# A change to a kernel

A Trainium2 kernel in raw Bass. Each change is traced through the code before it is run; then its result is given, and at the end why.

## The inputs

From the reference program:

~~~python
kernel_name = 'mk_seq_postln_d1_jaxref_r8_44db34'
~~~

The reference program's inputs, by name, type and shape:

~~~text
L0_attn_hidden_states: float32 [2, 1024, 512]
L0_attn_up_w: float32 [128, 512]
L0_attn_gate_w: float32 [128, 512]
L0_attn_local_point: float32 [128]
L0_attn_local_approx_output: float32 [512, 128]
L0_attn_fuse_weight: float32 [512, 128, 6]
L0_attn_discount_factor: float32 [6]
L0_attn_ffn_gate_w: float32 [1248, 512]
L0_attn_ffn_up_w: float32 [1248, 512]
L0_attn_ffn_down_w: float32 [512, 1248]
L0_ffn_c1_w: float32 [16, 512]
L0_ffn_c2_w: float32 [1792, 16]
L0_ffn_w1: float32 [1792, 512]
L0_ffn_w2t: float32 [1792, 512]
~~~

## The kernel

This version passes the check below. Parts that the changes do not touch are left out, as marked.

~~~python
from contextlib import ExitStack, contextmanager
import concourse.bass as bass
from concourse import mybir
F32 = mybir.dt.float32
F16 = mybir.dt.float16
BF16 = mybir.dt.bfloat16
I32 = mybir.dt.int32
U8 = mybir.dt.uint8
ALU = mybir.AluOpType
ACT = mybir.ActivationFunctionType
AX = mybir.AxisListType
ABSMAX = bass.bass_isa.ReduceOp.absmax
P = 128
TOKENS, H, S, G = 2048, 512, 128, 6
F1, F2, RANK, SPARSITY = 1248, 1792, 16, 32
THD, EPS = 2.5, 1e-5
KC = H // P
GT = 512
GROUPS = TOKENS // GT
TPG = GT // P
C1 = -(-F1 // P)
C2 = F2 // P
U1, U2 = C1 // 2, C2 // 2
# ... lines 24 to 27 left out
PB = PICK_COLS // SPARSITY
BPC = P // SPARSITY
W2_SLOT, W1_SLOT = 2 * H, 3 * H
W2_AT = 0
AUX_AT = W2_AT + C2 * W2_SLOT
AUX_WORDS = 2048
W1_AT = AUX_AT + AUX_WORDS
BIG_WORDS = W1_AT + C1 * W1_SLOT
XT_AT = W2_AT
FUSE_AT = XT_AT + 2 * KC * GT
UG_AT = FUSE_AT + (G + 1) * H
TERM_AT = UG_AT + KC * 2 * S
DELTA_AT = TERM_AT + (G + 1) * GT
assert DELTA_AT + 3 * GT <= AUX_AT
TOP = 13
# ... lines 43 to 49 stand in the diff
        self.engine, self.sem, self.base, self.n = engine, sem, 0, 0
    def did(self, instruction):
        instruction.then_inc(self.sem, 1)
        self.n += 1
    def settle(self):
        self.engine.wait_ge(self.sem, self.base + self.n)
    @contextmanager
    def loop(self, start, end, per):
        base, n = self.base, self.n
        with self.engine.Fori(start, end) as i:
            self.base, self.n = base + n + (i - start) * per, 0
            yield i
            assert self.n == per, (self.n, per)
        self.base, self.n = base, n + (end - start) * per
def program(nc, x, x_t, ug_t, point, discount, fuse_t, w1_all, c1_rep, c2_rep, w2_all, consts, out):
    ctx = ExitStack()
    with ctx:
        def sb(name, shape, dt):
            return ctx.enter_context(nc.sbuf_tensor(name, shape, dt))
        def sem(name):
            return ctx.enter_context(nc.semaphore(name))
        big = sb("big", [P, 2 * BIG_WORDS], F16)
        big16, big32 = big[:, :], big[:, :].bitcast(F32)
        rows = sb("rows", [P, GROUPS * TPG, H], F32)
        xs = sb("xs", [P, GROUPS * 2 * KC * GT], F16)
# ... lines 75 to 77 left out
        c1_parts = sb("c1_parts", [P, 2 * KC * P], F16)
# ... lines 79 to 83 left out
        disc_sb = sb("disc_sb", [P, G], F32)
        sc = sb("sc", [P, 64], F32)
# ... lines 86 to 88 left out
        x_part, x_all = sc[:, 0:4], sc[:, 4:8]
        w_part, w_all = sc[:, 8:12], sc[:, 12:16]
        x_exp, x_scale, x_inv = sc[:, 16:20], sc[:, 20:24], sc[:, 24:28]
        w_max, w_exp, w_scale, w_inv = sc[:, 28:30], sc[:, 30:32], sc[:, 32:34], sc[:, 34:36]
        gate_out, up_out, down_out = sc[:, 36:40], sc[:, 40:44], sc[:, 44:48]
        spare, hid_out = sc[:, 48:52], sc[:, 52:53]
        factor = sc[:, 53:53 + G]
# ... lines 96 to 101 left out
        xt = [words(XT_AT + i * KC * GT, KC * GT) for i in range(2)]
        fuse = [words(FUSE_AT + m * H, H) for m in range(G + 1)]
        ug = words(UG_AT, KC * 2 * S)
        term = [words(TERM_AT + m * GT, GT) for m in range(G + 1)]
        delta, keep, delta_keep = [words(DELTA_AT + i * GT, GT) for i in range(3)]
        w1_raw = words(W1_AT - W1_SLOT, C1 * W1_SLOT)
        w2_raw = words(W2_AT + W2_SLOT, C2 * W2_SLOT)
        def w1_part(s, k, part):
            at = 2 * W1_AT + k * 2 * H + part * H
            return lambda a, n: big16[:, bass.ds(s * (2 * W1_SLOT) + (at + a), n)]
        def w2_part(c, k, part):
            at = 2 * W2_AT + k * 2 * H + part * H
            return lambda a, n: big16[:, bass.ds(c * (2 * W2_SLOT) + (at + a), n)]
        def x_part16(g, part, kc, a=0, n=GT):
            return xs[:, bass.ds(g * (2 * KC * GT) + ((part * KC + kc) * GT + a), n)]
        act32 = [work32[:, j * GT:(j + 1) * GT] for j in range(2)]
        def act_part(pair, j, part, a=0, n=GT):
            return work[:, bass.ds((pair % 2) * (4 * GT) + (4 * GT + (2 * j + part) * GT + a), n)]
# ... lines 120 to 122 left out
        c1_raw = xs[:, (GROUPS - 1) * 2 * KC * GT:(GROUPS - 1) * 2 * KC * GT + 2 * KC * P].bitcast(F32)
        a32 = AUX_AT
        x1_part = [big16[:, 2 * a32 + i * H:2 * a32 + (i + 1) * H] for i in range(2)]
        a16 = 2 * (a32 + H)
        z_rest = words(a32 + H, P)
        z_hi = big16[:, a16 + 256:a16 + 384].bitcast(BF16)
        z_mid = big16[:, a16 + 384:a16 + 512].bitcast(BF16)
        z_stack = big16[:, a16 + 512:a16 + 640].bitcast(BF16)
        hit = [big16[:, a16 + 640 + i * PICK_COLS:a16 + 640 + (i + 1) * PICK_COLS] for i in range(2)]
        rank = [big16[:, a16 + 1536 + i * PICK_COLS:a16 + 1536 + (i + 1) * PICK_COLS] for i in range(2)]
        block_max = [words(a32 + H + 1216 + i * 16, PB) for i in range(2)]
        lower16 = words(a32 + H + 1248, P // 2).bitcast(BF16)
        assert a32 + H + 1248 + P // 2 <= W1_AT
        mask_at = 2 * (W1_AT + 5 * W1_SLOT)
        mask = big16[:, mask_at:mask_at + TPG * 2 * P].bitcast(BF16)
        def bank(name):
            return ctx.enter_context(nc.psum_tensor(name, [P, 512], F32))
# ... lines 140 to 146 stand in the diff
        w2_in = [sem("w2_in0"), sem("w2_in1")]
        out_done = sem("out_done")
        u_ready, delta_pre_ready, taylor_ready = sem("u_ready"), sem("delta_pre_ready"), sem("taylor_ready")
        gate_ready, up_ready, down_ready = sem("gate_ready"), sem("up_ready"), sem("down_ready")
        x1t_ready, z_ready, score_ready = sem("x1t_ready"), sem("z_ready"), sem("score_ready")
        hid_ready, sparse_ready = sem("hid_ready"), sem("sparse_ready")
        factor_ready, fuse_scaled, u_copied, xhi_ready = sem("factor_ready"), sem("fuse_scaled"), sem("u_copied"), sem("xhi_ready")
        silu_ready, act_hi = sem("silu_ready"), sem("act_hi")
        w1_hi, w2_hi = sem("w1_hi"), sem("w2_hi")
        x1_hi, x1t_copied, c1_hi = sem("x1_hi"), sem("x1t_copied"), sem("c1_hi")
        act_lo, max_ready = sem("act_lo"), sem("max_ready")
        vstep = sem("vstep")
        delta_ready, terms_ready, banks_added = sem("delta_ready"), sem("terms_ready"), sem("banks_added")
        max_part, x_scaled, w_scaled, xlo_ready = sem("max_part"), sem("x_scaled"), sem("w_scaled"), sem("xlo_ready")
        w1_lo, w2_lo, swiglu_ready = sem("w1_lo"), sem("w2_lo"), sem("swiglu_ready")
# ... lines 162 to 168 stand in the diff
        act_passed, vector_passed, tensor_passed = sem("act_passed"), sem("vector_passed"), sem("tensor_passed")
        def apart(engine, passed):
            engine.sem_inc(passed, 1)
# ... lines 172 to 185 stand in the diff
            load_xt(1)
            load_rows(0)
            sp.dma_start(c2_raw, c2_rep).then_inc(c2_in, 16)
            half = C1 // 2 * W1_SLOT
            for i in range(2):
                sp.dma_start(w1_raw[:, i * half:(i + 1) * half], w1_all[:, i * half:(i + 1) * half]).then_inc(w1_in[i], 16)
                load_rows(1 + i)
                g = 2 + i
                sp.wait_ge(delta_pre_ready, g - 1)
                sp.wait_ge(xlo_ready, g - 1)
                load_xt(g)
            load_rows(3)
            sp.wait_ge(taylor_ready, GROUPS * TPG)
            sp.wait_ge(xlo_ready, GROUPS)
            sp.wait_ge(w1_lo, 3 * C1)
            half = C2 // 2 * W2_SLOT
            for i in range(2):
                sp.dma_start(w2_raw[:, i * half:(i + 1) * half], w2_all[:, i * half:(i + 1) * half]).then_inc(w2_in[i], 16)
            for g in range(GROUPS - 1):
                sp.wait_ge(rows_out, TPG * (g + 1))
                sp.dma_start(out[g * GT:(g + 1) * GT, :].rearrange("(t p) m -> p t m", p=P),
                             rows[:, g * TPG:(g + 1) * TPG, :]).then_inc(out_done, 16)
            for t in range(TPG):
                tile = (GROUPS - 1) * TPG + t
                sp.wait_ge(rows_out, tile + 1)
                sp.dma_start(out[tile * P:(tile + 1) * P, :], rows[:, tile, :]).then_inc(out_done, 16)
            sp.wait_ge(out_done, 16 * (GROUPS - 1 + TPG))
        @block.tensor
        def _(pe):
            def split_product(dst, weights, g, stop=True):
                apart(pe, tensor_passed)
                for kc in range(KC):
                    for wp, xp in ((0, 0), (0, 1), (1, 0)):
                        mm = nc.tensor.matmul(dst[:, :], weights(wp)(kc * P, P), x_part16(g, xp, kc),
                                              start=(kc == 0 and wp == xp), stop=(stop and kc == KC - 1 and wp == 1))
                return mm
            def second_product(pair, j, weights, first, last, done=None, free=None):
                for t in range(TPG):
                    if free is not None:
                        pe.wait_ge(banks_added, free(t))
                    if t == 0 or free is not None:
                        apart(pe, tensor_passed)
                    for ap, wp in ((0, 0), (0, 1), (1, 0)):
                        mm = nc.tensor.matmul(acc[t][:, :], act_part(pair, j, ap, t * P, P), weights(wp)(0, H),
# ... lines 230 to 258 stand in the diff
                for part in range(2):
                    for kc in range(KC):
                        mm = nc.tensor.transpose(dst[:, :].bitcast(F16)[:, part * H + kc * P:part * H + (kc + 1) * P],
                                                 x1_part[part][:, kc * P:(kc + 1) * P], ident16[:, :])
                mm.then_inc(x1t_ready, 1)
            def z_product(tile, g, t, dst, free):
                pe.wait_ge(score_used, free)
                pe.wait_ge(x1t_copied, tile + 1)
                for kc in range(KC):
                    for wp, xp in ((0, 0), (0, 1), (1, 0)):
                        mm = nc.tensor.matmul(dst[:, 0:P], c1_parts[:, (wp * KC + kc) * P:(wp * KC + kc + 1) * P],
                                              x_part16(g, xp, kc, t * P, P),
                                              start=(kc == 0 and wp == xp), stop=(kc == KC - 1 and wp == 1))
                mm.then_inc(z_ready, 1)
            def scores(tile, k, dst):
                pe.wait_ge(z_stacked, tile + 1)
                nc.tensor.matmul(dst[:, 0:PICK_COLS], z_stack, c2_stack[:, k * PICK_COLS:(k + 1) * PICK_COLS],
                                 start=True, stop=True).then_inc(score_ready, 1)
            def unit1(g, u, tile=None, start=False):
                for j in range(2):
                    n = g * C1 + u * 2 + j
                    s = (C1 - 1 - j) - u * 2
                    if not (start and j == 0):
                        pe.wait_ge(silu_ready, n)
                    split_product(pa, lambda part: w1_part(s, 0, part), g).then_inc(gate_ready, 1)
                    if tile is not None:
# ... lines 285 to 289 left out
                    split_product(pb, lambda part: w1_part(s, 1, part), g).then_inc(up_ready, 1)
                    if tile is not None:
# ... lines 292 to 294 left out
            def down(g, u, kind, tile=None):
                before = g * U1 + u - 1
                for j in range(2):
                    m = before * 2 + j
                    slot = (C1 - 1 - j) - (u - 1) * 2 if kind != "last" else 1 - j
                    pe.wait_ge(act_lo, m + 1)
                    first, last = kind == "first" and j == 0, kind == "last" and j == 1
                    second_product(before, j, lambda part: w1_part(slot, 2, part), first, last,
                                   done=down_ready if last else None,
                                   free=(lambda t: added(1, g - 1, t)) if first else None)
                    if tile is not None:
# ... lines 306 to 312 left out
            pe.wait_ge(banks_added, added(0, GROUPS - 1, TPG - 1))
            pe.wait_ge(w1_lo, 3 * 2)
            pe.wait_ge(u_copied, GROUPS)
            pe.wait_ge(delta_ready, GROUPS)
            unit1(0, 0, start=True)
            pe.wait_ge(w1_lo, 3 * C1)
            def group1(g, picks):
# ... lines 320 to 322 left out
                with pe.Fori(2, U1) as u:
# ... lines 324 to 328 left out
            with pe.Fori(1, GROUPS - 1) as g:
# ... lines 330 to 333 left out
            def second2(g, u, kind, after_first):
                before = g * U2 + u - 1
                for j in range(2):
                    c = (u - 1) * 2 + j if kind != "last" else C2 - 2 + j
                    pe.wait_ge(act_lo, N1 + before * 2 + j + 1)
                    first, last = kind == "first" and j == 0, kind == "last" and j == 1
                    second_product(before + GROUPS * U1, j, lambda part: w2_part(c, 1, part), first, last,
                                   done=sparse_ready if last else None,
# ... lines 342 to 344 left out
            def hidden(dst, c, g, unit, j):
                apart(pe, tensor_passed)
                split_product(dst, lambda part: w2_part(c, 0, part), g, stop=False)
                if j == 0:
                    pe.wait_ge(mask_ready, unit + 1)
                for t in range(TPG):
                    mm = nc.tensor.matmul(dst[:, t * P:(t + 1) * P], mask[:, (t * 2 + j) * P:(t * 2 + j + 1) * P],
                                          lower16, start=False, stop=(t == TPG - 1))
                mm.then_inc(hid_ready, 1)
            def unit2(g, u, after_first, after_hidden, after_third, kind, start=False, by_tile=False):
                for j, dst in enumerate((pa, pb)):
                    n = g * C2 + u * 2 + j
                    if not start:
                        pe.wait_ge(act_hi, N1 + n - 1)
                    hidden(dst, u * 2 + j, g, g * U2 + u, j)
                    (after_first, after_hidden)[j]()
                if kind == "phase 1":
                    before = GROUPS * U1 - 1
                    for j in range(2):
                        pe.wait_ge(act_lo, before * 2 + j + 1)
                        second_product(before, j, lambda part: w1_part(1 - j, 2, part), False, j == 1,
                                       done=down_ready if j else None)
# ... lines 367 to 370 left out
            pe.wait_ge(w2_lo, 2 * C2 + 2)
# ... lines 372 to 388 left out
            with pe.Fori(0, 2) as g:
# ... lines 390 to 401 left out
            for g in (2, 3):
                unit2(g, 1, none, none, none, "first")
                with pe.Fori(2, U2) as u:
# ... lines 405 to 409 left out
            for t in range(TPG):
                for j in range(2):
                    for ap, wp in ((0, 0), (0, 1), (1, 0)):
                        mm = nc.tensor.matmul(acc[t][:, :], act_part(before + GROUPS * U1, j, ap, t * P, P),
                                              w2_part(C2 - 2 + j, 1, wp)(0, H), start=False, stop=(j == 1 and ap == 1))
                mm.then_inc(sparse_ready, 1)
        @block.scalar
        def _(act):
            act.wait_ge(small_in, 16 * 4)
            act.activation(factor, disc_sb[:, :], ACT.Exp, scale=-1.0).then_inc(factor_ready, 1)
            act.wait_ge(fuse_in, 16)
            act.wait_ge(factor_ready, 1)
            for m in range(1, G + 1):
                act.activation(fuse[m], fuse[m], ACT.Copy, scale=factor[:, m - 1:m]).then_inc(fuse_scaled, 1)
            def x_hi(g, i):
# ... lines 425 to 430 stand in the diff
                x_hi(g, g % 2)
# ... lines 432 to 445 stand in the diff
                    n = g * C1 + u * 2 + j
                    act.wait_ge(gate_ready, n + 1)
                    if not start:
                        act.wait_ge(act_lo, n - 1)
# ... lines 450 to 466 stand in the diff
                act.activation(x1_part[0], rows[:, bass.ds(tile, 1), :].rearrange("p a m -> p (a m)"), ACT.Copy,
                               scale=X1_SCALE).then_inc(x1_hi, 1)
            def x1t_copy(g, t, src):
                act.wait_ge(x1t_ready, g * TPG + (t + 1))
                apart(act, act_passed)
                dst = xs[:, bass.ds(g * (2 * KC * GT), 2 * KC * GT)].rearrange("p (k t) -> p k t", k=2 * KC)
                act.activation(dst[:, :, bass.ds(t * P, P)], src[:, :].bitcast(F16).rearrange("p (k t) -> p k t", k=2 * KC),
                               ACT.Copy).then_inc(x1t_copied, 1)
            def w2_high(c0, c1):
                act.wait_ge(w_scaled, 2)
                with act.Fori(c0, c1) as c:
                    for k in range(2):
                        act.wait_ge(w2_lo, c * 2 + (k + 1))
                        apart(act, act_passed)
                        act.activation(w2_part(c, k, 0)(0, H), big32[:, bass.ds(c * W2_SLOT + (W2_AT + W2_SLOT + k * H), H)],
                                       ACT.Copy, scale=w_scale[:, 1:2]).then_inc(w2_hi, 1)
# ... lines 483 to 495 stand in the diff
                    act.wait_ge(hid_ready, n + 1)
                    act.wait_ge(act_lo, N1 + n - 1)
                    apart(act, act_passed)
                    act.activation(act32[j], (pa, pb)[j][:, :], ACT.Relu, scale=HID_SCALE)
                    act.activation(act_part(GROUPS * U1 + g * U2 + u, j, 0), (pa, pb)[j][:, :], ACT.Relu,
                                   scale=HID_SCALE).then_inc(act_hi, 1)
                if t is not None:
                    x1_high(t + (GROUPS - 1) * TPG)
                    x1t_copy(GROUPS - 1, t, pick_a)
            with act.Fori(0, 2) as g:
                hidden(g, 0)
                for i in range(2):
                    hidden(g, 3 * i + 1, g * 2 + i)
                    hidden(g, 3 * i + 2)
                    hidden(g, 3 * i + 3)
            with act.Fori(2, GROUPS) as g:
                with act.Fori(0, U2) as u:
                    hidden(g, u)
        @block.gpsimd
        def _(pool):
            def reduce_max(i):
                what, col = MAX_ORDER[i]
                part, whole = {"x": (x_part, x_all), "w": (w_part, w_all), "c1": (c1_part, c1_all)}[what]
                pool.wait_ge(max_part, i + 1)
                nc.gpsimd.partition_all_reduce(whole[:, col:col + 1], part[:, col:col + 1], P, ABSMAX).then_inc(max_ready, 1)
# ... lines 521 to 525 left out
            with pool.Fori(0, 3) as u:
# ... lines 527 to 529 left out
            with pool.Fori(3, GROUPS * (U1 + U2)) as u:
# ... lines 531 to 533 left out
        def _(dve):
# ... lines 535 to 537 left out
            dve.sem_inc(banks_added, TPG)
            dve.sem_inc(score_used, PICKS)
            dve.sem_inc(w2_lo, 2)
            def power_scales(m, e, s, inv, signal):
                m, e, s, inv = (a.bitcast(I32) for a in (m, e, s, inv))
                step(v.tensor_scalar(e, m, 0x7F800000, None, ALU.bitwise_and))
                settle()
                step(v.tensor_scalar(e, e, float((127 - 40) << 23), float((127 + 40) << 23), ALU.max, ALU.min))
                settle()
                step(v.tensor_scalar(inv, e, float(-(TOP << 23)), None, ALU.add))
                v.tensor_scalar(s, e, -1.0, float((254 + TOP) << 23), ALU.mult, ALU.add).then_inc(signal, 1)
            def take_tile(tile, t, scalar):
                r = rows[:, bass.ds(tile, 1), :].rearrange("p a m -> p (a m)")
                v.scalar_tensor_tensor(out=r, in0=acc[t][:, :], scalar=scalar, in1=r,
                                       op0=ALU.mult, op1=ALU.add).then_inc(banks_added, 1)
            dve.wait_ge(small_in, 16 * 4)
            step(v.tensor_copy(ident16[:, :], ident32))
            step(v.tensor_copy(rev16[:, :], const_sb[:, 6:6 + SPARSITY]))
            def stack_c2():
                dve.wait_ge(c2_in, 16)
# ... lines 558 to 566 left out
                    if i < 2:
                        step(v.tensor_tensor(c2_raw, c2_raw, c2_round, ALU.subtract))
                        settle()
                dve.wait_ge(c2_stacked, 1)
            def weights_max(i, src, halves, col):
                dve.wait_ge(halves[i], 16)
                half = src.shape[1] // 2
                v.tensor_reduce(w_part[:, col:col + 1], src[:, i * half:(i + 1) * half], axis=AX.X, op=ALU.max,
                                apply_absolute_value=True).then_inc(max_part, 1)
            def w1_low(d0, d1):
                for d in range(d0, d1):
                    s = C1 - 1 - d
                    for k in range(3):
                        dve.wait_ge(w1_hi, 3 * d + k + 1)
                        v.scalar_tensor_tensor(out=w1_part(s, k, 1)(0, H), in0=w1_raw[:, s * W1_SLOT + k * H:s * W1_SLOT + (k + 1) * H],
# ... lines 582 to 587 stand in the diff
                dve.wait_ge(w_scaled, 1)
                settle()
                step(v.tensor_scalar(gate_out, x_inv, w_inv[:, 0:1], None, ALU.mult))
                step(v.tensor_scalar(up_out, x_scale, w_scale[:, 0:1], 2.0 ** -59, ALU.mult, ALU.mult))
                settle()
                step(v.scalar_tensor_tensor(out=spare, in0=gate_out, scalar=2.0 ** 59, in1=gate_out, op0=ALU.mult, op1=ALU.mult))
                settle()
                step(v.tensor_scalar(down_out, spare, w_inv[:, 0:1], None, ALU.mult))
# ... lines 596 to 608 stand in the diff
                step(v.scalar_tensor_tensor(out=keep, in0=delta, scalar=-THD, in1=delta, op0=ALU.is_ge, op1=ALU.mult))
                settle()
                step(v.scalar_tensor_tensor(out=delta_keep, in0=delta, scalar=THD, in1=keep, op0=ALU.is_le, op1=ALU.mult))
                for m in range(2, G + 1):
                    dve.wait_ge(terms_ready, g * G + m - 1)
# ... lines 614 to 619 stand in the diff
                v.scalar_tensor_tensor(out=lo, in0=xt[i], scalar=x_scale[:, g:g + 1], in1=hi,
                                       op0=ALU.mult, op1=ALU.subtract).then_inc(xlo_ready, 1)
                if g == 0:
                    v.tensor_reduce(c1_part, c1_raw, axis=AX.X, op=ALU.max, apply_absolute_value=True).then_inc(max_part, 1)
                    dve.wait_ge(max_ready, 2)
                    power_scales(c1_all, c1_exp, c1_scale, c1_inv, c1_scaled)
                    dve.wait_ge(c1_hi, 1)
                    v.scalar_tensor_tensor(out=c1_parts[:, KC * P:2 * KC * P], in0=c1_raw, scalar=c1_scale,
# ... lines 628 to 644 stand in the diff
                n = g * C1 + u * 2 + j
                dve.wait_ge(up_ready, n + 1)
                dve.wait_ge(silu_ready, n + 1)
                v.scalar_tensor_tensor(out=act32[j], in0=pb[:, :], scalar=up_out[:, bass.ds(g, 1)], in1=act32[j],
                                       op0=ALU.mult, op1=ALU.mult).then_inc(swiglu_ready, 1)
            def row(g, t):
                return rows[:, bass.ds(g * TPG + t, 1), :].rearrange("p a m -> p (a m)")
            def take(g, ready, scalar, tiles=range(TPG)):
                for t in tiles:
                    dve.wait_ge(ready, g * TPG + (t + 1))
                    take_tile(g * TPG + t, t, scalar)
            def moments(g, phase, tiles=range(TPG)):
                for t in tiles:
                    dve.wait_ge(banks_added, added(phase, g, t))
                    apart(dve, vector_passed)
                    step(v.bn_stats(stats[:, t, :], row(g, t)))
                settle()
                apart(dve, vector_passed)
                for t in tiles:
                    step(v.bn_aggr(mv[:, t, :], stats[:, t, :]))
            def normalise(g, signal, tiles=range(TPG)):
                at = slice(tiles[0], tiles[-1] + 1)
                ve_, y_, ya_ = ve[:, at], y[:, at], ya[:, at]
                settle()
                step(v.tensor_scalar(ve_, mv[:, at, 1], EPS, None, ALU.add))
                settle()
                step(v.tensor_scalar(ya_.bitcast(I32), ve_.bitcast(I32), 1, None, ALU.logical_shift_right))
                settle()
                step(v.tensor_scalar(y_.bitcast(I32), ya_.bitcast(I32), -1.0, float(0x5F3759DF), ALU.mult, ALU.add))
                settle()
                for _ in range(NEWTON):
                    step(v.scalar_tensor_tensor(out=ya_, in0=y_, scalar=-0.5, in1=y_, op0=ALU.mult, op1=ALU.mult))
                    settle()
                    step(v.tensor_tensor(ya_, ya_, ve_, ALU.mult))
                    settle()
                    step(v.scalar_tensor_tensor(out=y_, in0=ya_, scalar=1.5, in1=y_, op0=ALU.add, op1=ALU.mult))
                    settle()
                for t in tiles:
                    v.tensor_scalar(row(g, t), row(g, t), mv[:, t, 0:1], y[:, t:t + 1],
                                    ALU.subtract, ALU.mult).then_inc(signal, 1)
# ... lines 685 to 723 left out
            def w2_low(c0, c1):
                dve.wait_ge(w_scaled, 2)
                with dve.Fori(c0, c1) as c:
                    for k in range(2):
                        dve.wait_ge(w2_hi, c * 2 + (k + 1))
                        v.scalar_tensor_tensor(out=w2_part(c, k, 1)(0, H), in0=big32[:, bass.ds(c * W2_SLOT + (W2_AT + W2_SLOT + k * H), H)],
                                               scalar=w_scale[:, 1:2], in1=w2_part(c, k, 0)(0, H),
                                               op0=ALU.mult, op1=ALU.subtract).then_inc(w2_lo, 1)
            for u in range(3):
                for j in range(2):
                    swiglu(0, u, j)
                    if u:
                        i = 2 * (u - 1) + j
                        dve.wait_ge(w2_in[u - 1], 16)
                        quarter = C2 * W2_SLOT // 4
                        step(v.tensor_reduce(x_part[:, i:i + 1], w2_raw[:, i * quarter:(i + 1) * quarter], axis=AX.X,
                                             op=ALU.max, apply_absolute_value=True))
            settle()
            v.tensor_reduce(w_part[:, 2:3], x_part, axis=AX.X, op=ALU.max).then_inc(max_part, 1)
            dve.wait_ge(max_ready, len(MAX_ORDER))
            power_scales(w_all[:, 2:3], w_exp[:, 1:2], w_scale[:, 1:2], w_inv[:, 1:2], w_scaled)
# ... lines 745 to 757 stand in the diff
                swiglu(g, u, 0)
                pick(tile, 1, pick_b)
                if nxt is not None:
                    x1_low(nxt)
                pick(tile, 2, pick_a)
                swiglu(g, u, 1)
                pick(tile, 3, pick_b)
            TILE_STEPS = Z_STEPS + PICKS * PICK_STEPS
            def group1(g):
                moments(g - 1, 1)
                swiglu(g, 1, 0)
                normalise(g - 1, x1_ready)
                swiglu(g, 1, 1)
# ... lines 771 to 778 stand in the diff
                unit1(g + 1, 0, g * TPG - 1)
                take(g, down_ready, down_out[:, bass.ds(g, 1)])
            group1(GROUPS - 1)
            def make_mask(g, u):
                if not (isinstance(g, int) and isinstance(u, int) and g == u == 0):
                    dve.wait_ge(hid_ready, (g * U2 + u) * 2)
                shape = [P, TPG, 2 * BPC, SPARSITY]
                v.tensor_tensor(mask.rearrange("p (t b j) -> p t b j", t=TPG, b=2 * BPC),
                                rev16[:, :].unsqueeze(1).unsqueeze(1).broadcast_to(shape),
                                winner[:, bass.ds(g * TPG, TPG), bass.ds(u * (2 * BPC), 2 * BPC)].unsqueeze(3).broadcast_to(shape),
                                ALU.not_equal).then_inc(mask_ready, 1)
            tile = (GROUPS - 1) * TPG - 1
            settle()
            dve.wait_ge(up_ready, N1)
            make_mask(0, 0)
# ... lines 794 to 796 left out
            take(GROUPS - 1, down_ready, down_out[:, GROUPS - 1:GROUPS])
            def picked_units(g, norm):
# ... lines 799 to 814 left out
                take(g, sparse_ready, hid_out)
            def norm_phase1():
                moments(GROUPS - 1, 1)
                normalise(GROUPS - 1, x1_ready)
            def norm_phase2(g):
                moments(g, 2)
                normalise(g, rows_out)
            picked_units(0, norm_phase1)
            picked_units(1, lambda: norm_phase2(0))
            settle()
            for g in (2, 3):
                make_mask(g, 1)
                norm_phase2(g - 1)
                with dve.Fori(2, U2) as u:
                    make_mask(g, u)
# ... lines 830 to 839 stand in the diff
    c = np.zeros((P, CONST_COLS), np.float32)
    for p in range(P):
        piece = p // RANK
        c[p, piece // 3] = 1
        c[p, 3 + piece % 3] = 1
    c[:, 6:6 + SPARSITY] = np.arange(SPARSITY, 0, -1)
    c[:, 6 + SPARSITY:] = np.eye(P)
    return c
def kernel(L0_attn_hidden_states, L0_attn_up_w, L0_attn_gate_w, L0_attn_local_point, L0_attn_local_approx_output,
           L0_attn_fuse_weight, L0_attn_discount_factor, L0_attn_ffn_gate_w, L0_attn_ffn_up_w, L0_attn_ffn_down_w,
           L0_ffn_c1_w, L0_ffn_c2_w, L0_ffn_w1, L0_ffn_w2t):
    import numpy as np
    import concourse.bacc as bacc
    from concourse import mybir as _mybir
    from concourse.bass_utils import run_bass_kernel_spmd
    a = np.asarray
    X = a(L0_attn_hidden_states).reshape(TOKENS, H)
    def chunks_first(w):
        return w.reshape(-1, P, KC, P).transpose(3, 0, 2, 1)
    def padded(w, axis):
        pad = [(0, 0), (0, 0)]
        pad[axis] = (0, C1 * P - F1)
        return np.pad(w, pad)
    gate, up = (chunks_first(padded(a(w), 0)).reshape(P, C1, H) for w in (L0_attn_ffn_gate_w, L0_attn_ffn_up_w))
    down = padded(a(L0_attn_ffn_down_w), 1).T.reshape(C1, P, H).transpose(1, 0, 2)
    w1 = chunks_first(a(L0_ffn_w1)).reshape(P, C2, H)
    w2 = a(L0_ffn_w2t).reshape(C2, P, H).transpose(1, 0, 2)
    fuse = np.concatenate([a(L0_attn_local_approx_output)[:, :, None], a(L0_attn_fuse_weight)], axis=2)
    ug = np.concatenate([a(L0_attn_up_w), a(L0_attn_gate_w)], axis=0)
    arrays = {
        "x": X,
        "x_t": X.T.reshape(KC, P, TOKENS).transpose(1, 0, 2),
        "ug_t": ug.T.reshape(KC, P, 2 * S).transpose(1, 0, 2).reshape(P, -1),
        "point": a(L0_attn_local_point).reshape(S, 1),
        "discount": np.tile(a(L0_attn_discount_factor).reshape(1, G), (P, 1)),
        "fuse_t": fuse.transpose(1, 2, 0).reshape(S, -1),
        "w1_all": np.stack([gate, up, down], axis=2).reshape(P, -1),
        "c1_rep": np.tile(a(L0_ffn_c1_w).T.reshape(KC, P, RANK).transpose(1, 0, 2), (1, 1, COPIES)).reshape(P, -1),
# ... lines 878 to 884 left out
    args.append(nc.dram_tensor("out_0", (TOKENS, H), F32, kind="ExternalOutput").ap())
# ... lines 886 to 888 left out
~~~

## The check

Each version is built for the chip and then run in the instruction-level simulator with its race detector on. The run must end, and the outputs must be finite and agree with the reference within bounds. A version can fail by a data race, a semaphore race, a deadlock, NaN or inf, wrong values, a read of memory that it has not written, or a refusal by the build. The simulator fills memory that was never written with NaN and refuses most reads of bytes that still belong to an earlier tile.

## Change 1, to the kernel above

~~~diff
--- before.py
+++ after.py
@@ -43,7 +43,7 @@
 X1_SCALE = 2.0 ** 9
 HID_SCALE = 2.0 ** -17
 CONST_COLS = 6 + SPARSITY + P
-MAX_ORDER = [("x", 0), ("c1", 0), ("x", 1), ("x", 2), ("w", 0), ("w", 1), ("x", 3), ("w", 2)]
+MAX_ORDER = [("x", 0), ("c1", 0), ("x", 1), ("w", 0), ("x", 2), ("w", 1), ("x", 3), ("w", 2)]
 LOWER = 2.0 ** 34
 class Steps:
     def __init__(self, engine, sem):
@@ -140,7 +140,8 @@
         pa, pb, pick_a, pick_b = bank("pa"), bank("pb"), bank("pick_a"), bank("pick_b")
         acc = [bank(f"acc{t}") for t in range(TPG)]
         pick_bank = [pick_a, pick_b]
-        ug_in, fuse_in, small_in, c2_in = sem("ug_in"), sem("fuse_in"), sem("small_in"), sem("c2_in")
+        fuse_in, small_in, c2_in = sem("fuse_in"), sem("small_in"), sem("c2_in")
+        first_in = [sem(f"first_in{kc}") for kc in range(KC)]
         xt_in = [sem("xt_in0"), sem("xt_in1")]
         rows_in = [sem(f"rows_in{g}") for g in range(GROUPS)]
         w1_in = [sem("w1_in0"), sem("w1_in1")]
@@ -162,7 +163,8 @@
         x1_ready, x1_lo, z_stacked, score_used = sem("x1_ready"), sem("x1_lo"), sem("z_stacked"), sem("score_used")
         c1_scaled, c1_lo = sem("c1_scaled"), sem("c1_lo")
         c2_stacked, mask_ready, rows_out = sem("c2_stacked"), sem("mask_ready"), sem("rows_out")
-        W2_FIRST = 2
+        W2_UNIT, W2_FIRST = 5, 2
+        W1_EARLY = 3
         N1 = GROUPS * C1
         def added(phase, g, t):
             return TPG * (1 + GROUPS * phase) + TPG * g + (t + 1)
@@ -172,14 +174,15 @@
         block = ctx.enter_context(nc.Block())
         @block.sync
         def _(sp):
-            sp.dma_start(ug, ug_t).then_inc(ug_in, 16)
+            for kc in range(KC):
+                sp.dma_start(ug[:, kc * 2 * S:(kc + 1) * 2 * S], ug_t[:, kc * 2 * S:(kc + 1) * 2 * S]).then_inc(first_in[kc], 16)
+                sp.dma_start(xt[0][:, kc * GT:(kc + 1) * GT], x_t[:, kc, 0:GT]).then_inc(first_in[kc], 16)
             def load_xt(g):
                 sp.dma_start(xt[g % 2].rearrange("p (k t) -> p k t", k=KC),
                              x_t[:, :, g * GT:(g + 1) * GT]).then_inc(xt_in[g % 2], 16)
             def load_rows(g):
                 sp.dma_start(rows[:, g * TPG:(g + 1) * TPG, :],
                              x[g * GT:(g + 1) * GT, :].rearrange("(t p) m -> p t m", p=P)).then_inc(rows_in[g], 16)
-            load_xt(0)
             for dst, src in ((point_sb[:, :], point), (disc_sb[:, :], discount), (const_sb[:, :], consts), (c1_raw, c1_rep)):
                 sp.dma_start(dst, src).then_inc(small_in, 16)
             sp.dma_start(words(FUSE_AT, (G + 1) * H), fuse_t).then_inc(fuse_in, 16)
@@ -230,29 +233,31 @@
                                               start=(first and ap == wp), stop=(last and ap == 1))
                     if done is not None:
                         mm.then_inc(done, 1)
-            pe.wait_ge(ug_in, 16)
             ug_v = ug.rearrange("p (k s) -> p k s", k=KC)
-            with pe.Fori(0, GROUPS // 2) as h:
-                for i in range(2):
-                    g = h * 2 + i
-                    pe.wait_ge(xt_in[i], h * 16 + 16)
-                    for dst, col, done in ((pa, 0, u_ready), (pb, S, delta_pre_ready)):
-                        for kc in range(KC):
-                            mm = nc.tensor.matmul(dst[:, :], ug_v[:, kc, col:col + S], xt[i][:, kc * GT:(kc + 1) * GT],
-                                                  start=(kc == 0), stop=(kc == KC - 1))
-                        mm.then_inc(done, 1)
-                    for m in range(G + 1):
-                        if m == 0:
-                            pe.wait_ge(u_copied, g + 1)
-                            pe.wait_ge(fuse_scaled, G)
-                            pe.wait_ge(banks_added, g * TPG + TPG)
-                        else:
-                            pe.wait_ge(terms_ready, g * G + m)
-                        for t in range(TPG):
-                            mm = nc.tensor.matmul(acc[t][:, :], term[m][:, t * P:(t + 1) * P], fuse[m],
-                                                  start=(m == 0), stop=(m == G))
-                            if m == G:
-                                mm.then_inc(taylor_ready, 1)
+            def phase0(g, i):
+                for dst, col, done in ((pa, 0, u_ready), (pb, S, delta_pre_ready)):
+                    for kc in range(KC):
+                        if g == 0 and col == 0:
+                            pe.wait_ge(first_in[kc], 32)
+                        mm = nc.tensor.matmul(dst[:, :], ug_v[:, kc, col:col + S], xt[i][:, kc * GT:(kc + 1) * GT],
+                                              start=(kc == 0), stop=(kc == KC - 1))
+                    mm.then_inc(done, 1)
+                for m in range(G + 1):
+                    if m == 0:
+                        pe.wait_ge(u_copied, g + 1)
+                        pe.wait_ge(fuse_scaled, G)
+                        pe.wait_ge(banks_added, g * TPG + TPG)
+                    else:
+                        pe.wait_ge(terms_ready, g * G + m)
+                    for t in range(TPG):
+                        mm = nc.tensor.matmul(acc[t][:, :], term[m][:, t * P:(t + 1) * P], fuse[m],
+                                              start=(m == 0), stop=(m == G))
+                        if m == G:
+                            mm.then_inc(taylor_ready, 1)
+            for g in range(GROUPS):
+                if g:
+                    pe.wait_ge(xt_in[g % 2], (g + 1) // 2 * 16)
+                phase0(g, g % 2)
             def transposes(tile, dst, free):
                 pe.wait_ge(x1_lo, tile + 1)
                 pe.wait_ge(score_used, free)
@@ -425,6 +430,14 @@
                 act.wait_ge(x_scaled, g + 1)
                 act.activation(xs[:, bass.ds(g * (2 * KC * GT), KC * GT)], xt[i], ACT.Copy,
                                scale=x_scale[:, bass.ds(g, 1)]).then_inc(xhi_ready, 1)
+            def w1_high(d0, d1):
+                for d in range(d0, d1):
+                    s = C1 - 1 - d
+                    for k in range(3):
+                        if d:
+                            act.wait_ge(w1_lo, 3 * (d - 1) + k + 1)
+                        act.activation(w1_part(s, k, 0)(0, H), w1_raw[:, s * W1_SLOT + k * H:s * W1_SLOT + (k + 1) * H],
+                                       ACT.Copy, scale=w_scale[:, 0:1]).then_inc(w1_hi, 1)
             for g in range(GROUPS):
                 act.wait_ge(u_ready, g + 1)
                 act.activation(term[0], pa[:, :], ACT.Copy).then_inc(u_copied, 1)
@@ -432,14 +445,10 @@
                 if g == 0:
                     act.wait_ge(c1_scaled, 1)
                     act.activation(c1_parts[:, 0:KC * P], c1_raw, ACT.Copy, scale=c1_scale).then_inc(c1_hi, 1)
-            act.wait_ge(w_scaled, 1)
-            for d in range(C1):
-                s = C1 - 1 - d
-                for k in range(3):
-                    if d:
-                        act.wait_ge(w1_lo, 3 * (d - 1) + k + 1)
-                    act.activation(w1_part(s, k, 0)(0, H), w1_raw[:, s * W1_SLOT + k * H:s * W1_SLOT + (k + 1) * H],
-                                   ACT.Copy, scale=w_scale[:, 0:1]).then_inc(w1_hi, 1)
+                if g == 2:
+                    act.wait_ge(w_scaled, 1)
+                    w1_high(0, W1_EARLY)
+            w1_high(W1_EARLY, C1)
             def swiglu(g, u, start=False, tile=None, weights=None):
                 pair = g * U1 + u
                 for j in range(2):
@@ -450,17 +459,19 @@
                     apart(act, act_passed)
                     act.activation(act32[j], pa[:, :], ACT.Silu, scale=gate_out[:, bass.ds(g, 1)]).then_inc(silu_ready, 1)
                     if weights is not None and j == 1:
-                        w2_high(weights, weights + W2_FIRST)
+                        w2_high(weights + 1, weights + 2)
                     act.wait_ge(swiglu_ready, n + 1)
                     apart(act, act_passed)
                     act.activation(act_part(pair, j, 0), act32[j], ACT.Copy).then_inc(act_hi, 1)
+                    if weights is not None and j == 0:
+                        w2_high(weights, weights + 1)
                     if tile is not None:
                         if j == 0:
                             x1_high(tile)
                         else:
                             x1t_copy(g - 1, u - 1, pick_a)
                 if weights is not None:
-                    w2_high(weights + W2_FIRST, weights + C2 // 2)
+                    w2_high(weights + W2_FIRST, min(weights + W2_UNIT, C2))
             def x1_high(tile):
                 act.wait_ge(x1_ready, tile + 1)
                 apart(act, act_passed)
@@ -483,13 +494,15 @@
             swiglu(0, 0, start=True)
             with act.Fori(1, 3) as u:
                 swiglu(0, u)
-            for u in (3, 4):
-                swiglu(0, u, weights=(u - 3) * (C2 // 2))
+            for i in range(3):
+                swiglu((3 + i) // U1, (3 + i) % U1, weights=i * W2_UNIT)
             act.wait_ge(w2_lo, 2 * C2 + 2)
-            with act.Fori(1, GROUPS) as g:
-                swiglu(g, 0)
+            with act.Fori(1, GROUPS - 1) as g:
                 with act.Fori(1, U1) as u:
                     swiglu(g, u, tile=g * TPG + u - (TPG + 1))
+                swiglu(g + 1, 0)
+            with act.Fori(1, U1) as u:
+                swiglu(GROUPS - 1, u, tile=u + (GROUPS - 1) * TPG - (TPG + 1))
             def hidden(g, u, t=None):
                 for j in range(2):
                     n = g * C2 + u * 2 + j
@@ -582,6 +595,7 @@
                                                scalar=w_scale[:, 0:1], in1=w1_part(s, k, 0)(0, H),
                                                op0=ALU.mult, op1=ALU.subtract).then_inc(w1_lo, 1)
             def scale_phase1():
+                dve.wait_ge(max_ready, MAX_ORDER.index(("w", 1)) + 1)
                 step(v.tensor_tensor(w_max[:, 0:1], w_all[:, 0:1], w_all[:, 1:2], ALU.max))
                 settle()
                 power_scales(w_max[:, 0:1], w_exp[:, 0:1], w_scale[:, 0:1], w_inv[:, 0:1], w_scaled)
@@ -596,13 +610,15 @@
                 settle()
             for g in range(GROUPS):
                 i = g % 2
-                dve.wait_ge(xt_in[i], 16 * (g // 2 + 1))
+                if g == 0:
+                    for kc in range(KC):
+                        dve.wait_ge(first_in[kc], 32)
+                else:
+                    dve.wait_ge(xt_in[i], 16 * ((g + 1) // 2))
                 v.tensor_reduce(x_part[:, g:g + 1], xt[i], axis=AX.X, op=ALU.max,
                                 apply_absolute_value=True).then_inc(max_part, 1)
                 dve.wait_ge(delta_pre_ready, g + 1)
                 v.tensor_scalar(delta, pb[:, :], point_sb[:, 0:1], None, ALU.subtract).then_inc(delta_ready, 1)
-                dve.wait_ge(max_ready, MAX_ORDER.index(("x", g)) + 1)
-                power_scales(x_all[:, g:g + 1], x_exp[:, g:g + 1], x_scale[:, g:g + 1], x_inv[:, g:g + 1], x_scaled)
                 dve.wait_ge(delta_ready, g + 1)
                 dve.wait_ge(u_copied, g + 1)
                 v.tensor_tensor(term[1], term[0], delta, ALU.mult).then_inc(terms_ready, 1)
@@ -614,6 +630,9 @@
                     if m == 5:
                         settle()
                     v.tensor_tensor(term[m], term[m - 1], delta_keep if m == 5 else delta, ALU.mult).then_inc(terms_ready, 1)
+                    if m == 3:
+                        dve.wait_ge(max_ready, MAX_ORDER.index(("x", g)) + 1)
+                        power_scales(x_all[:, g:g + 1], x_exp[:, g:g + 1], x_scale[:, g:g + 1], x_inv[:, g:g + 1], x_scaled)
                 dve.wait_ge(xhi_ready, g + 1)
                 lo = xs[:, ((g * 2 + 1) * KC) * GT:((g * 2 + 2) * KC) * GT]
                 hi = xs[:, (g * 2 * KC) * GT:((g * 2 + 1) * KC) * GT]
@@ -628,17 +647,18 @@
                                            in1=c1_parts[:, 0:KC * P], op0=ALU.mult, op1=ALU.subtract).then_inc(c1_lo, 1)
                 if g == 1:
                     stack_c2()
+                    weights_max(0, w1_raw, w1_in, 0)
                 if g == 2:
-                    for half in range(2):
-                        weights_max(half, w1_raw, w1_in, half)
+                    weights_max(1, w1_raw, w1_in, 1)
+                    scale_phase1()
+                    w1_low(0, W1_EARLY)
                 if g == 3:
-                    scale_phase1()
-                    w1_low(0, 6)
+                    w1_low(W1_EARLY, C1 - 1)
                 dve.wait_ge(rows_in[g], 16)
                 for t in range(TPG):
                     dve.wait_ge(taylor_ready, g * TPG + t + 1)
                     take_tile(g * TPG + t, t, 1.0)
-            w1_low(6, C1)
+            w1_low(C1 - 1, C1)
             dve.wait_ge(w1_lo, 3 * C1)
             step(v.tensor_scalar(lower16, ident32, -LOWER, None, ALU.mult))
             def swiglu(g, u, j):
@@ -745,13 +765,12 @@
             settle()
             step(v.scalar_tensor_tensor(out=hid_out, in0=w_inv[:, 1:2], scalar=2.0 ** 8, in1=w_inv[:, 1:2],
                                         op0=ALU.mult, op1=ALU.mult))
-            for u in (3, 4):
-                c = (u - 3) * (C2 // 2)
-                swiglu(0, u, 0)
+            for i in range(3):
+                g, u, c = (3 + i) // U1, (3 + i) % U1, i * W2_UNIT
+                swiglu(g, u, 0)
                 w2_low(c, c + W2_FIRST)
-                swiglu(0, u, 1)
-                w2_low(c + W2_FIRST, c + C2 // 2)
-            dve.wait_ge(w2_lo, 2 * C2 + 2)
+                swiglu(g, u, 1)
+                w2_low(c + W2_FIRST, min(c + W2_UNIT, C2))
             def unit1(g, u, tile, nxt=None):
                 stack_z(tile, pick_b)
                 pick(tile, 0, pick_a)
@@ -771,8 +790,7 @@
                 x1_low(g * TPG - TPG)
                 with steps.loop(2, U1, TILE_STEPS) as u:
                     unit1(g, u, (g - 1) * TPG + (u - 2), (g - 1) * TPG + (u - 1))
-            for j in range(2):
-                swiglu(1, 0, j)
+            dve.wait_ge(w2_lo, 2 * C2 + 2)
             take(0, down_ready, down_out[:, 0:1])
             with steps.loop(1, GROUPS - 1, NORM_STEPS + TPG * TILE_STEPS) as g:
                 group1(g)
@@ -830,10 +848,10 @@
                 if g == 2:
                     make_mask(3, 0)
                     take(2, sparse_ready, hid_out)
-            for tiles in (range(0, 2), range(2, TPG)):
-                take(3, sparse_ready, hid_out, tiles)
-                moments(3, 2, tiles)
-                normalise(3, rows_out, tiles)
+            for t in range(TPG):
+                take(3, sparse_ready, hid_out, [t])
+                moments(3, 2, [t])
+            normalise(3, rows_out)
 INPUTS = ["x", "x_t", "ug_t", "point", "discount", "fuse_t", "w1_all", "c1_rep", "c2_rep", "w2_all", "consts"]
 def constants():
     import numpy as np
~~~

### Trace

1. The diff, hunk by hunk.
   - `MAX_ORDER` swaps ("x", 2) and ("w", 0).
   - `ug_in` is replaced by `first_in[0..3]`. The `ug` and first `xt` loads are split per kc, and `load_xt(0)` is gone.
   - New constants are `W2_UNIT = 5` and `W1_EARLY = 3`.
   - The PE Taylor phase becomes a Python loop over `phase0(g, i)`, touching pa, pb and acc.
   - ACT gets `w1_high(d0, d1)`, called with (0, 3) at g == 2 and (3, 10) after the loop.
   - ACT `swiglu` moves the `w2_high` calls, and the unit loops are re-cut.
   - `scale_phase1` gains a `max_ready` wait and moves from g == 3 to g == 2.
   - DVE `power_scales` for x moves behind term m == 3. `weights_max` is split over g == 1 and g == 2, and `w1_low` is re-cut.
   - DVE runs swiglu plus w2 work in three units, and the `w2_lo` wait moves.
   - The tail takes group 3 tile by tile, then makes one `normalise`.

2. First loads. Each `first_in[kc]` receives two DMAs of 16, and both readers wait for 32, the full sum, so no partial count can satisfy them. On PE the wait stands before each kc matmul of column 0. The `delta_pre` product comes later on the same engine, so every piece has been waited for. DVE waits for all four before `tensor_reduce(x_part[:, 0:1], xt[0])`. The four [P, 256] and [P, 512] pieces cover `ug` and `xt[0]` completely.

3. xt waits. `xt_in[1]` reaches 16 from load 1 and 32 from load 3, while `xt_in[0]` reaches 16 from load 2. PE uses `(g + 1) // 2 * 16`, which gives 16, 16, 32 for g = 1, 2, 3. DVE uses the same numbers. SP issues load 2 after `delta_pre_ready` 1 and `xlo_ready` 1, so `xt[0]` has no remaining readers. The counts agree.

4. Order of maxima. DVE increments `max_part` for x0, c1 (g 0), x1, w0 (g 1), x2, w1 (g 2), x3 (g 3), w2 (later). The new `MAX_ORDER` is exactly x0, c1, x1, w0, x2, w1, x3, w2. The c1 wait on `max_ready` 2 still holds. In `scale_phase1`, index of ("w", 1) plus 1 is 6, already incremented at g == 2. The Pool calls are in left-out lines, but `reduce_max(i)` waits for i + 1.

5. Deadlock between ACT and DVE over w1? At g = 2 ACT does `x_hi(2)`, waits `w_scaled` 1, then runs `w1_high(0, 3)`. DVE finishes `xlo` 2, runs `scale_phase1`, then `w1_low(0, 3)`. Tile d of ACT needs `w1_lo` 3(d-1)+k+1, which DVE gives after `w1_hi` 3(d-1)+k+1. ACT then handles g = 3 and continues with d = 3..9, while DVE has d = 3..8 in g == 3 and d = 9 after it. ACT needs `w1_lo` up to 27 for d = 9, which is available at the end of d = 8. No cycle forms here.

6. Do early w1 writes hit raw data? Part slot s lies at `W1_AT + s * W1_SLOT`, the raw bytes of slot s + 1. Slot 9 writes past the raw end, and slot 8 writes over raw 9 only after `w1_lo` for d = 0. The maxima over both halves precede `w_scaled`. That overlap closes.

7. `scale_phase1` moved one group earlier, so which values does its body read? After `power_scales(w_max...)` it runs:
   `step(v.tensor_scalar(gate_out, x_inv, w_inv[:, 0:1], None, ALU.mult))`
   `step(v.tensor_scalar(up_out, x_scale, w_scale[:, 0:1], 2.0 ** -59, ALU.mult, ALU.mult))`
   Here `x_inv` is `sc[:, 24:28]` and `x_scale` is `sc[:, 20:24]`, both four columns wide. The writer is `power_scales(x_all[:, g:g + 1], ..., x_scale[:, g:g + 1], x_inv[:, g:g + 1], x_scaled)`, one column per g.

8. By trips: g = 0 writes columns 20 and 24, g = 1 writes 21 and 25, g = 2 writes 22 and 26 (at m == 3, before the call). Columns 23 and 27 are written in trip g = 3. Before the change the call stood in `if g == 3`, after that trip's `power_scales`. Now it runs in trip g = 2 and reads 23 and 27 unwritten.

9. Could something else fill them? The printed writers of `sc` in 20:28 are the scale slices, and x_part (0:4) and w_part (8:12) do not overlap 20:28. The later w `power_scales` writes `w_exp`, `w_scale` and `w_inv` only. Lines 535 to 537 are left out; between them `v`, `step` and `settle` must be bound, and no printed line clears `sc`. If something did clear it, group 3 would still get a wrong scale of zero.

10. Is the result rebuilt later? No second `scale_phase1` call and no other write to `gate_out`, `up_out`, `down_out` appears. Columns 39, 43 and 47 thus hold NaN from the simulator's fill. ACT reads `gate_out[:, bass.ds(g, 1)]` for Silu at g = 3, and DVE reads `down_out[:, GROUPS - 1:GROUPS]` in `take`, so rows of group 3 become NaN. `spare` and `down_out` inherit it already in trip 2.

11. Moved x `power_scales`: `lo` reads `x_scale[:, g:g + 1]` after `xhi_ready` g + 1, which ACT gives only after `x_scaled` g + 1. That read is ordered.

12. The w2 units: i = 0, 1, 2 gives (g, u) = (0, 3), (0, 4), (1, 0) with c = 0, 5, 10. ACT covers c, c + 1, then c + 2 to c + 4, and the last ends at min(15, 14) = 14. DVE covers 0..4, 5..9, 10..13. ACT emits w2 chunk c + 1 after silu j = 1, before waiting for `swiglu_ready` j = 1, and DVE needs both chunks before that swiglu, so neither blocks the other. The final `w2_lo` is 2 + 28 = 30 = `2 * C2 + 2`.

13. ACT's loops give (1, 1..4), (2, 0), (2, 1..4), (3, 0), (3, 1..4), matching the former sequence. In the tail, `[t]` serves `tiles[0]`, `moments` waits `banks_added`, and `normalise(3, rows_out)` settles first and increments four times in tile order, so the SP waits 13..16 are met.

14. Ranking. The only fault found is certain on every schedule: the early `scale_phase1` multiplies the not yet written column 3 of `x_inv` and `x_scale`. With the fill being NaN, it should surface as NaN in `gate_out`, then in the outputs of group 3. The same event can be named as a read of unwritten memory, the second choice. The forecast is NaN on the way, at that `tensor_scalar`.

Verdict before the run: it produces NaN or inf (chance of passing: 3 in 100).

### Result

The version read memory that it had not written, or went out of bounds.

~~~text
RuntimeError: Attempt to read data for sbuf tensor sc (id: 18) accessed memory that's partially uninitialized
~~~

## Trying a fix

Steps 7 and 8 found it. The message's `sc` is the tensor behind `x_inv` and `x_scale`; its "partially uninitialized" part is columns 27 and 23, which `scale_phase1` reads in trip 2. The `w_scaled` half must stay early; the products need trip 3's scales.

~~~diff
--- before.py
+++ after.py
@@ -601,4 +601,5 @@
                 power_scales(w_max[:, 0:1], w_exp[:, 0:1], w_scale[:, 0:1], w_inv[:, 0:1], w_scaled)
                 dve.wait_ge(w_scaled, 1)
+            def outputs_phase1():
                 settle()
                 step(v.tensor_scalar(gate_out, x_inv, w_inv[:, 0:1], None, ALU.mult))
@@ -654,4 +655,5 @@
                     w1_low(0, W1_EARLY)
                 if g == 3:
+                    outputs_phase1()
                     w1_low(W1_EARLY, C1 - 1)
                 dve.wait_ge(rows_in[g], 16)
~~~

In trip 3 all four columns exist; `xhi_ready` 4 covers the last `x_scale`, and the opening `settle()` covers `x_inv` and `w_inv`. The new risk is that `w1_lo` 6 no longer implies finished products. PE still waits for group 3's `banks_added`, raised after the closing `settle()`, so ACT's `gate_out` read stays ordered. No semaphore count changes. A second fault in left-out lines, around the re-cut units, remains possible. Chance of passing: 88 in 100.

The patched version passed the check.

The run confirms that moving the products to `outputs_phase1()` in trip 3 cures the fault; the patched version was not run on a chip. The weight scale and `w1_low(0, W1_EARLY)` stay in trip 2, and no wait is added. Only the early place of the four products (`gate_out`, `up_out`, `spare` and `down_out`) is given up. The try named two columns for the message, but by code order the refused read is the first product's, of `x_inv`, whose unwritten column is 27 alone; column 23 is read only by the product after it. The pass tests the remaining hunks together, so none is proven alone.

## Why change 1 failed

The rule is the simulator's, shown by the message: a VectorE `tensor_scalar` that reads SBUF bytes never written is refused. Before the change, the call at `g == 3` came after that trip's `power_scales`, which protected the four-column reads. By the code a chip would be harmed too (not run): no printed line recomputes `gate_out`, `up_out` or `down_out`, so group 3 would be scaled by whatever `sc` held.

The trace in hindsight. The trace found the cause, but its forecast put NaN first and the unwritten read second. Steps 7 and 8 decided it. Step 14 is false in "it should surface as NaN in `gate_out`": the simulator refused the read of `sc`, so no product reached an output. Step 10's "Columns 39, 43 and 47 thus hold NaN", "rows of group 3 become NaN" and "`spare` and `down_out` inherit it already in trip 2" fail likewise, since the run stopped at the read.

Step 13's "`[t]` serves `tiles[0]`" is loose but harmless: only `normalise` reads `tiles[0]`, and the new tail calls it with its default range. The result and the pass together settle the doubt in step 9: the patch moved only the products, so the refused read was one of theirs, and left-out lines 535 to 537 had not filled all of `sc`.

To carry over. When a read is moved earlier, check every operand against the bytes written by then; a full-width operand of a buffer that a loop fills one column per trip is complete only after the last trip's write. Where the checker refuses unwritten reads, expect that refusal before any NaN from the same bytes.
